# A change to a kernel

A Trainium2 kernel in Tile. Each change is traced through the code before it is run; then its result is given, and at the end why.

## The inputs

From the reference program:

~~~python
kernel_name = 'mk_gnn_preln_d2_gnn_r8_45eb65'
~~~

The reference program's inputs, by name, type and shape:

~~~text
x: float32 [12500, 64]
src: int32 [200000]
dst: int32 [200000]
edge_attr_64: float32 [200000, 64]
L0_gnn_W1l: float32 [64, 64]
L0_gnn_W1r: float32 [64, 64]
L0_gnn_b1: float32 [64]
L0_gnn_W2l: float32 [64, 64]
L0_gnn_W2r: float32 [64, 64]
L0_gnn_b2: float32 [64]
L1_gnn_W1: float32 [192, 64]
L1_gnn_b1: float32 [64]
L1_gnn_W2: float32 [64, 64]
L1_gnn_b2: float32 [64]
~~~

## The kernel

This version passes the check below. Parts that the changes do not touch are left out, as marked.

~~~python
from contextlib import ExitStack
from itertools import chain, zip_longest
import concourse.bass as bass
import concourse.tile as tile
from concourse import mybir
from concourse._compat import with_exitstack
from concourse.masks import make_identity
FT = mybir.dt.float32
BF = mybir.dt.bfloat16
I32 = mybir.dt.int32
AF = mybir.ActivationFunctionType
OP = mybir.AluOpType
AX = mybir.AxisListType
P = 128
def find_blocks(tc, work, psum, begin_i, bad, dst, nb, blk, win):
    nc = tc.nc
    E = dst.shape[0]
    R = 80
    C = E // R
    F = 500
    d = work.tile([R, C], I32, name="find_d")
    nc.sync.dma_start(d, dst.rearrange("(r c) -> r c", c=C))
    n = work.tile([R, 2], I32, name="find_n")
# ... lines 24 to 28 left out
    down = work.tile([R, C], BF, name="find_down")
# ... lines 30 to 32 left out
    flags = work.tile([R, 1], FT, name="find_flags")
    nc.vector.tensor_reduce(flags, down, AX.X, OP.max)
    yield
    q = work.tile([R, C], I32, name="find_q")
    nc.vector.tensor_scalar(q, d, blk.bit_length() - 1, None, op0=OP.arith_shift_right)
    yield
    qb = work.tile([R, C], BF, name="find_qb")
    nc.vector.tensor_copy(qb, q)
    yield
    ids_i = work.tile([R, nb], I32, name="find_ids_i")
    nc.gpsimd.iota(ids_i, pattern=[[1, nb]], base=0, channel_multiplier=0)
    ids = work.tile([R, nb], FT, name="find_ids")
    nc.vector.tensor_copy(ids, ids_i)
    own_i = work.tile([R, 1], I32, name="find_own_i")
    nc.gpsimd.iota(own_i, pattern=[[0, 1]], base=0, channel_multiplier=1)
    own = work.tile([R, 1], FT, name="find_own")
    nc.vector.tensor_copy(own, own_i)
    first = work.tile([R, 1], FT, name="find_first")
    nc.vector.tensor_copy(first, q[:, 0:1])
    less = work.tile([R, nb], FT, name="find_less")
    nc.vector.tensor_scalar(less, ids, first, None, op0=OP.is_gt)
    ones = work.tile([R, R], FT, name="find_ones")
    nc.vector.memset(ones, 1.0)
    pn = psum.tile([R, nb], FT, name="find_pn")
    nc.tensor.matmul(pn, ones, less, start=True, stop=True)
    yield
    pick = work.tile([R, nb], BF, name="find_pick")
    nc.vector.tensor_scalar(pick, pn, -1.0, own, op0=OP.add, op1=OP.is_equal)
    pm = psum.tile([nb, 1], FT, name="find_pm")
    nc.tensor.matmul(pm, less, ones[:, 0:1], start=True, stop=True)
    row = work.tile([nb, C], FT, name="find_row")
    for k in range(0, C, F):
        yield
        pr = psum.tile([nb, F], FT, name="find_pr", bufs=2)
# ... lines 67 to 69 left out
    s = work.tile([nb, 3], FT, name="find_s")
# ... lines 71 to 74 left out
    ident = work.tile([P, P], FT, name="find_ident")
    make_identity(nc, ident)
    pt = psum.tile([1, P], FT, name="find_pt")
# ... lines 78 to 80 left out
    line = work.tile([1, nb + 1], FT, name="find_line")
    nc.vector.tensor_scalar(line[:, 0:nb], pt[:, 0:nb], 0.0, None, op0=OP.max)
    nc.vector.memset(line[:, nb:], float(E))
    begin = work.tile([1, nb], FT, name="find_begin")
    nc.vector.tensor_scalar(begin, line[:, 0:nb], float(E - win), None, op0=OP.min)
    nc.vector.tensor_copy(begin_i, begin)
    many = work.tile([1, nb], FT, name="find_many")
# ... lines 88 to 90 left out
    pf = psum.tile([1, P], FT, name="find_pf")
    nc.tensor.transpose(pf[:, :R], flags, ident[:R, :R])
    yield
    f = work.tile([1, 1], FT, name="find_f")
# ... lines 95 to 115 left out
):
    nc = tc.nc
    N, D = x.shape
    E = src.shape[0]
    BLK = 2 * P
    NB = -(-N // BLK)
    NP = NB * BLK
    FULL = N // BLK
    REST = N - FULL * BLK
    CH = 7
# ... lines 126 to 128 left out
    T = 34
    TG = T // 2
    WIN = P * T
    S = P
    J = 4
    BJ = 11
    EARLY = J * BJ
    LATE = NB - EARLY
    assert LATE > 0
    order = [[B for j in range(J) for B in range(j, EARLY, J)], [*range(EARLY, NB)]]
    place = {B: (n, f) for n, o in enumerate(order) for f, B in enumerate(o)}
    def table_of(B):
        return (B % J, BJ, B // J) if B < EARLY else (J, LATE, B - EARLY)
    G = 4
    G3 = 8
    PART = 16
    consts = ctx.enter_context(tc.tile_pool(name="consts", bufs=1))
    dram = ctx.enter_context(tc.tile_pool(name="dram", bufs=1, space=bass.MemoryType.DRAM))
    begin_i = consts.tile([1, NB], I32, name="begin_i")
    bad = consts.tile([1, 1], FT, name="bad")
    first = ExitStack()
    first_in = first.enter_context(tc.tile_pool(name="first_in", bufs=1))
    xs_all = [first_in.tile([P, CH, 2, D], FT, name=f"xs{s}") for s in range(NB // CH)]
# ... lines 152 to 159 left out
    find_work = first.enter_context(tc.tile_pool(name="find", bufs=1))
    find_psum = first.enter_context(tc.tile_pool(name="find_ps", bufs=1, space=bass.MemoryType.PSUM))
    finding = find_blocks(tc, find_work, find_psum, begin_i, bad, dst, NB, BLK, WIN)
    next(finding)
    tb = consts.tile([P, NB, 2, D3], BF, name="tb")
    ZW = BJ * D
    ZB = -(-ZW // D3)
    nc.vector.memset(tb[:, NB - ZB:], 0.0)
    zero = tb[:, NB - ZB:].rearrange("p b h d -> p (b h d)").bitcast(FT)[:, :ZW]
    ident = consts.tile([P, P], FT, name="ident")
    make_identity(nc, ident)
    ident_b = consts.tile([P, P], BF, name="ident_b")
    nc.vector.tensor_copy(ident_b, ident)
    local = consts.tile([P, 2, P, 2], BF, name="local")
    every = consts.tile([P, 2 * P], BF, name="every")
    nid = consts.tile([P, 2], FT, name="nid")
    with tc.tile_pool(name="ints", bufs=1) as ints:
        local_i = ints.tile([P, 2, P, 2], I32, name="local_i")
# ... lines 178 to 180 left out
        nid_i = ints.tile([P, 2], I32, name="nid_i")
# ... lines 182 to 184 left out
    wsr = consts.tile([P, 2, 2, D], FT, name="wsr")
    we = consts.tile([P, 2, D], FT, name="we")
    wo = consts.tile([P, 2, D], FT, name="wo")
# ... lines 188 to 190 left out
    with tc.tile_pool(name="raw", bufs=1) as raws, \
            tc.tile_pool(name="raw_ps", bufs=1, space=bass.MemoryType.PSUM) as raw_ps:
        for n, (l, r) in enumerate(((w1l, w1r), (w2l, w2r))):
            raw = raws.tile([D, 2, D], FT, name=f"wraw{n}")
            nc.scalar.dma_start(raw[:, 0], l)
            nc.scalar.dma_start(raw[:, 1], r)
            p = raw_ps.tile([P, D], FT, name="pW", bufs=2)
            nc.tensor.transpose(p, raw.rearrange("o a d -> o (a d)"), ident[:D, :D])
            w = consts.tile([P, D], FT, name=f"wcat{n}")
# ... lines 200 to 206 left out
    for n, b in enumerate((b1, b2, lb1, lb2)):
        t = consts.tile([P, D], FT, name=f"bias{n}")
        nc.scalar.dma_start(t, b.partition_broadcast(P))
        bias.append(t)
    terms = [dram.tile([S * NB * b, D], FT, name=f"terms{j}") for j, b in enumerate([BJ] * J + [LATE])]
    srow_b = dram.tile([NB, NB * S], BF, name="srow_b")
    srow_k = [dram.tile([NB, len(o) * S], BF, name=f"srow_k{n}") for n, o in enumerate(order)]
    drow_k = [dram.tile([NB, len(o) * S], BF, name=f"drow_k{n}") for n, o in enumerate(order)]
    sums_mem = dram.tile([NB * P, 2 * W3], FT, name="sums_mem")
    x2_mem = dram.tile([NP, D], FT, name="x2_mem")
    b_mem = dram.tile([NP, D3], BF, name="b_mem")
    def zeros(tables):
        n = 2
        for k in range(0, NB, n):
            m = min(n, NB - k)
            for j in tables:
                w = (BJ if j < J else LATE) * D
                nc.sync.dma_start(terms[j].rearrange("(p n r) d -> p n (r d)", p=P, n=NB)[:, k:k + m],
                                  zero[:, :w].unsqueeze(1).to_broadcast([P, m, w]))
                yield
    clearing = zeros(range(2))
    ta = consts.tile([P, NB, 2, D3], BF, name="ta")
    CELLS = NB * NB
    scol_at = [0, NB * EARLY + NB * EARLY % 2]
    SCOLS = scol_at[1] + NB * LATE
    scol = consts.tile([P, SCOLS + 1], BF, name="scol")
    dcol = consts.tile([P, CELLS + 1], BF, name="dcol")
    nc.vector.memset(scol, 0.0)
    pos_late = consts.tile([P, LATE, T], I32, name="pos_late")
    nc.vector.memset(dcol[:, CELLS:], 0.0)
    RB = 5
    rcnt = consts.tile([P, NB, 2], FT, name="rcnt")
    def of_block(ap, B):
        return ap[B * BLK:(B + 1) * BLK].rearrange("(p h) d -> p h d", h=2)
    def node_rows(ap, B, sb):
        if B < FULL:
            return of_block(ap, B), sb
        return ap[FULL * BLK:N].rearrange("(p h) d -> p h d", h=2), sb[:REST // 2]
    def bc(ap, n):
        return ap.unsqueeze(len(ap.shape)).to_broadcast([*ap.shape, n])
    def rows(b, n):
        return b.unsqueeze(1).to_broadcast([P, n, D])
    def layernorm_relu(work, o, v, n):
        st = work.tile([P, 3, n], FT, name=f"ln_st{n}")
        nc.vector.tensor_reduce(st[:, 0], v, AX.X, OP.add)
        nc.vector.tensor_scalar(st[:, 0], st[:, 0], 1.0 / D, None, op0=OP.mult)
        xc = work.tile([P, n, D], FT, name=f"ln_xc{n}")
        nc.vector.tensor_sub(xc, v, bc(st[:, 0], D))
        yield
        sq = work.tile([P, n, D], FT, name=f"ln_sq{n}")
# ... lines 257 to 267 left out
    def three(work, o, v, sub):
        n = v.shape[1]
        r = work.tile([P, n, D], FT, name=f"three_r{n}", bufs=3)
        nc.scalar.copy(o[:, :, 0:D], v)
        yield
        sub(r, v, o[:, :, 0:D])
        yield
        nc.scalar.copy(o[:, :, D:2 * D], r)
        yield
        sub(o[:, :, 2 * D:], r, o[:, :, D:2 * D])
    def edge_terms(work, psum, groups, ITEMS, U):
# ... lines 279 to 282 left out
        def load(blocks, t0, m):
            n = len(blocks)
            e = work.tile([P, ITEMS, 2 * D], FT, name="edges")
            for i, B in enumerate(blocks):
                s = nc.sync.value_load(begin_i[0:1, B:B + 1], min_val=0, max_val=E - WIN)
                a = edge[bass.ds(s, WIN)].rearrange("(p t) d -> p t d", t=T)
                nc.sync.dma_start(e[:, i * m:(i + 1) * m].rearrange("p c d -> p (c d)"),
                                  a[:, 2 * t0:2 * (t0 + m)].rearrange("p t d -> p (t d)"))
            return e
        def scatter(o, unit):
            for h in range(2):
                for c, (B, tg, _) in enumerate(unit):
                    assert sorted_blocks() > B
                    t = 2 * tg + h
                    j, n, _ = table_of(B)
                    nc.gpsimd.indirect_dma_start(
                        out=terms[j][:], out_offset=bass.IndirectOffsetOnAxis(
                            ap=pos_of(B)[:, t:t + 1], axis=0),
                        in_=o[:, c, h], in_offset=None,
# ... lines 302 to 304 left out
        before = iter(())
        ahead = load(*loads[0])
        for at, (blocks, t0, m) in enumerate(loads):
# ... lines 308 to 310 left out
            for u, unit in enumerate(units):
                k = len(unit)
                pt = psum.tile([P, 4, P], FT, name="pE")
# ... lines 314 to 318 left out
                et = work.tile([P, U, P], FT, name="edges_t", bufs=2 if U == 4 else 1)
# ... lines 320 to 324 left out
                pm = psum.tile([P, 4, 2, D], FT, name="pE")
# ... lines 326 to 333 left out
                o = work.tile([P, U, 2, D], FT, name="terms_o", bufs=3 if U == 4 else 2)
# ... lines 335 to 337 left out
        for _ in before:
            pass
    class Beside:
        def __init__(self, steps, pace):
            self.steps, self.pace, self.due = steps, pace, 0.0
        def passed(self, us):
            self.due += us
            while self.due >= self.pace and self.steps is not None:
                self.due -= self.pace
                if next(self.steps, self) is self:
                    self.steps = None
        def rest(self):
            while self.steps is not None:
                self.passed(self.pace)
    class Line:
        def __init__(self):
            self.all = []
        def tick(self, new=None):
            if new is not None:
                self.all.append(new)
            self.all = [g for g in self.all if next(g, self) is not self]
        def tick_behind(self, new):
            next(new)
            self.tick()
            self.all.append(new)
        def finish(self):
            while self.all:
                self.tick()
    def features():
        def some(work, s):
            h = work.tile([P, 2 * CH, D], FT, name="h1", bufs=3)
            yield from layernorm_relu(work, h, xs_all[s].rearrange("p b h d -> p (b h) d"), 2 * CH)
            yield from three(work, ta[:, s * CH:(s + 1) * CH].rearrange("p b h d -> p (b h) d"), h,
                             nc.gpsimd.tensor_sub)
        with tc.tile_pool(name="in", bufs=3) as work:
            line = Line()
            for s in range(NB // CH):
                line.tick(some(work, s))
                next(finding, None)
                line.tick()
                next(finding, None)
            while line.all:
                line.tick()
                next(finding, None)
            for _ in finding:
                pass
    for _ in clearing:
        pass
    features()
    first.close()
    clearing = chain(zeros(range(2, J)), zeros([J]))
    psum_x = ctx.enter_context(tc.tile_pool(name="psum_x", bufs=1, space=bass.MemoryType.PSUM))
    terms_in = ExitStack()
    terms_work = terms_in.enter_context(tc.tile_pool(name="terms", bufs=2, side="right"))
    pos = terms_work.tile([P, EARLY, T], I32, name="pos", bufs=1)
    def pos_of(B):
        return pos[:, B] if B < EARLY else pos_late[:, B - EARLY]
    sorting = ExitStack()
    def made_cells(work, psum):
        def made(name, shape, dtype, pattern, base, mul):
            i = made_in.tile(shape, I32, name=f"{name}_i")
            nc.gpsimd.iota(i, pattern=pattern, base=base, channel_multiplier=mul)
            o = work.tile(shape, dtype, name=name, bufs=1)
            nc.vector.tensor_copy(o, i)
            return o
        with tc.tile_pool(name="made", bufs=1, side="right") as made_in:
# ... lines 404 to 406 left out
            own = work.tile([P, NB, 2], BF, name="own", bufs=1)
            diag_i = made_in.tile([P, NB, 2], I32, name="diag_i")
            nc.gpsimd.iota(diag_i, pattern=[[1, NB], [0, 2]], base=0, channel_multiplier=-1)
            nc.vector.tensor_scalar(own, diag_i, 0.0, None, op0=OP.is_equal)
            gap_i = made_in.tile([P, P], I32, name="gap_i")
            nc.gpsimd.iota(gap_i, pattern=[[1, P]], base=0, channel_multiplier=-1)
            lead = work.tile([P, P], BF, name="lead", bufs=1)
            nc.vector.tensor_scalar(lead, gap_i, 0.0, None, op0=OP.is_gt)
            gap = made_in.tile([P, P], BF, name="gap")
            nc.vector.tensor_scalar(gap, ident, -float(S), None, op0=OP.mult)
            nc.vector.tensor_add(lead, lead, gap)
        ones = work.tile([P, P], BF, name="ones", bufs=1)
        nc.vector.memset(ones, 1.0)
        before = [work.tile([NB, T + 2], BF, name=f"before{n}", bufs=1) for n in range(2)]
        for b in before:
            nc.vector.memset(b, 0.0)
        flat_ones = work.tile([NB, T], FT, name="flat_ones", bufs=1)
        nc.vector.memset(flat_ones, 1.0)
        most = work.tile([NB, 1], FT, name="most", bufs=1)
        nc.vector.memset(most, 0.0)
        batch = {}
        def edges_in(B0, queue):
            B1 = B0 + CH
            i = work.tile([P, 2, CH, T], I32, name="ids_i", bufs=1)
            for B in range(B0, B1):
                s = queue.value_load(begin_i[0:1, B:B + 1], min_val=0, max_val=E - WIN)
                for n, ap in enumerate((src, dst)):
                    queue.dma_start(i[:, n, B - B0], ap[bass.ds(s, WIN)].rearrange("(p t) -> p t", t=T))
            for _ in range(4):
                yield
            kv, slo, dlo = (work.tile([P, CH, T], BF, name=n) for n in ("kv", "slo", "dlo"))
            f = work.tile([P, 2, CH, T], FT, name="ids_f", bufs=1)
# ... lines 439 to 443 left out
            hi = work.tile([P, CH, T], I32, name="ids_hi", bufs=1)
# ... lines 445 to 451 left out
        def pairs(a):
            return a.rearrange("p (g c) -> p g c", c=2)
        def mid(a, n):
            return a.unsqueeze(2).to_broadcast([a.shape[0], a.shape[1], n, 2])
        def lead_(a, n):
            return a.unsqueeze(1).to_broadcast([a.shape[0], n, a.shape[1], 2])
        def flat(a):
            return a.rearrange("p g k c -> p g (k c)")
        def sort(B):
            kv, slo, dlo = batch[B]
            v = work.tile([P, TG, 3, NB, 2], BF, name="hot3", bufs=1)
            nc.vector.tensor_tensor(v[:, :, 0], mid(pairs(kv), NB), lead_(kexp, TG), op=OP.is_equal)
            yield
            many = psum.tile([P, 512], FT, name="pX")
# ... lines 466 to 472 left out
            w = work.tile([NB, TG, NB, 2], BF, name="wide", bufs=1)
            nc.vector.tensor_mul(w, mid(pairs(b[:, 0:T]), NB), lead_(own[:NB], TG))
            nc.vector.tensor_max(most, most, b[:, T:T + 1])
            r = work.tile([P, TG, NB, 2], BF, name="ranks", bufs=1)
            for n, g0 in enumerate(range(0, TG, 5)):
                yield
                g1 = min(g0 + 5, TG)
                p = psum.tile([P, 512], FT, name="pX")
# ... lines 481 to 492 left out
            rank = work.tile([P, T], FT, name="rank", bufs=1)
            nc.vector.tensor_reduce(pairs(rank), r[:, :, 0:k].rearrange("p g k c -> p g c k"), AX.X, OP.min)
            rb = work.tile([P, T], BF, name="rank_b", bufs=1)
            nc.vector.tensor_scalar(rb, rank, float(S), None, op0=OP.add)
            halves = []
            for g0, g1 in ((0, (TG + 1) // 2), ((TG + 1) // 2, TG)):
                yield
                hot = work.tile([P, (TG + 1) // 2, S, 2], BF, name="hot_r")
# ... lines 501 to 503 left out
            p = psum.tile([P, 512], FT, name="pX")
            for g0, g1, hot in halves:
# ... lines 506 to 510 left out
                if g0 == 0:
                    j, n, f = table_of(B)
                    q = work.tile([P, T], FT, name="pos_f", bufs=1)
# ... lines 514 to 516 left out
            o = work.tile([2 * NB, S], BF, name="rows_o")
# ... lines 518 to 520 left out
            F = len(order[n])
# ... lines 522 to 524 left out
            p = psum.tile([P, 512], FT, name="pX")
# ... lines 526 to 531 left out
        for _ in edges_in(0, nc.scalar):
            pass
        coming = iter(())
        for B in range(NB):
# ... lines 536 to 542 left out
        p = psum.tile([P, 512], FT, name="pX")
        nc.tensor.transpose(p[0:1, :NB], most, ident[:NB, :NB])
        flag = work.tile([1, 1], FT, name="flag", bufs=1)
# ... lines 546 to 548 left out
    STEPS = 13
    sorted_to = [0]
    def sorted_blocks():
        return sorted_to[0] // STEPS
    sorter = made_cells(sorting.enter_context(tc.tile_pool(name="cells", bufs=2, side="right")), psum_x)
    while sorted_blocks() < 1:
        next(sorter)
    def sort_to(a):
        while sorter is not None and sorted_to[0] < STEPS * (1 + min((a + 4) / 14, 1 + (a + 12) / NB)):
            if next(sorter, sorter) is sorter:
                break
    groups = [[q, q + 1] for q in range(0, 3 * J, J)] + [[q + 2, q + 3] for q in range(0, 3 * J, J)]
    groups += [[*range(q, q + J)] for q in range(3 * J, EARLY, J)]
    beside = Beside(edge_terms(terms_work, psum_x, groups, 12, 4), 4.15)
    def wait_rows(work, name, mem, c0, c1):
        t = work.tile([P, PART * S], BF, name=name)
        flat = mem.rearrange("a b -> (a b)")
        nc.sync.dma_start(t[:, :(c1 - c0) * S], flat[c0 * S:c1 * S].partition_broadcast(P))
        return t
    def turned(work, name, r, n):
        o = work.tile([P, 2, PART * S], BF, name=name)
        def steps():
            for h in range(2):
                nc.vector.tensor_scalar(o[:, h, :n * S], r[:, :n * S], nid[:, h:h + 1], None, op0=OP.is_equal)
                yield
        return o, steps()
    def hot(work, cols, bufs, g=G):
        o = work.tile([P, g // 2, 2 * P, 2], BF, name="hot", bufs=bufs)
        n = cols.shape[1] // 2
        nc.vector.tensor_tensor(
            o[:, :n],
            cols.rearrange("p (g c) -> p g c", c=2).unsqueeze(2).to_broadcast([P, n, 2 * P, 2]),
            local.rearrange("p h q c -> p (h q) c").unsqueeze(1).to_broadcast([P, n, 2 * P, 2]),
            op=OP.is_equal)
        return o
    class Sums:
        def __init__(self, psum):
            self.psum, self.acc = psum, {}
        def add(self, o, r, a, z, done, row=NB, q=None):
            for i in range(a, z):
                c, (B, k) = i - a, divmod(i, row)
                if k == 0:
                    self.acc[B] = self.psum.tile([P, 2, 2 * P], FT, name="acc")
                n = 2 * o.shape[1]
                for h in range(2):
                    lt = (o[:, c // 2, h * P:(h + 1) * P, c % 2] if c < n else
                          q[:, c - n, h * P:(h + 1) * P])
                    nc.tensor.matmul(self.acc[B][:, h, :W3], lt, r[:, c, 0:W3],
                                     start=k + h == 0, stop=k == row - 1 and h == 1,
                                     skip_group_check=True)
                if k == row - 1:
                    done(B, self.acc.pop(B))
    turn = [0]
    def rows_with_one(pool):
        made = [pool.tile([P, G, W3 + 1], BF, name=f"rows{n}", bufs=1) for n in range(RB)]
        for r in made:
            nc.vector.memset(r[:, :, D3:], 1.0)
        def next_rows():
            turn[0] += 1
            return made[turn[0] % RB]
        return next_rows
    def parts(g, cells=CELLS):
        for c0 in range(0, cells, PART):
            c1 = min(c0 + PART, cells)
            yield c0, c1, [(a, min(a + g, c1)) for a in range(c0, c1, g)]
    def even(a, z):
        return slice(a, z + (z - a) % 2)
    psum = ctx.enter_context(tc.tile_pool(name="sums_ps", bufs=2, space=bass.MemoryType.PSUM))
    sums = Sums(psum)
    layers = ExitStack()
    gather = layers.enter_context(tc.tile_pool(name="gather_ps", bufs=4, space=bass.MemoryType.PSUM))
    work = layers.enter_context(tc.tile_pool(name="layers", bufs=2))
    next_rows = rows_with_one(work)
    line = Line()
    second = [None]
    def conv(layer, table, w, b, finish, B, acc):
        yield
        v = work.tile([P, 2, W3], FT, name="sums")
        nc.scalar.copy(v, acc[:, :, :W3])
        yield
        m = work.tile([P, 2, 2, D], FT, name="both")
# ... lines 630 to 634 left out
        if layer == 0:
            c = work.tile([P, 2], FT, name="cnt")
# ... lines 637 to 639 left out
        yield
        for h in range(2):
            nc.tensor.transpose(acc[:, h, :P], m[:, h].rearrange("p a d -> p (a d)"), ident)
        ct = work.tile([P, 2, P], FT, name="both_t")
        nc.scalar.copy(ct, acc[:, :, :P])
        yield
        for h in range(2):
            nc.tensor.matmul(acc[:, h, P:P + D], ct[:, h], w, start=True, stop=True)
        o = work.tile([P, 2, D], FT, name="conv")
# ... lines 649 to 651 left out
    def after_conv1(B, o):
        g = work.tile([P, 2, D], FT, name="g", bufs=3)
        nc.scalar.activation(g, o, AF.Relu)
        yield from three(work, tb[:, B], g, nc.vector.tensor_sub)
    def after_conv2(B, o):
        v = second[0].tile([P, 2, D], FT, name="x2", bufs=3)
# ... lines 658 to 664 left out
        h = second[0].tile([P, 2, D], FT, name="h2")
# ... lines 666 to 668 left out
        pt = psum_x.tile([P, 4, P], FT, name="pX")
        nc.tensor.transpose(pt[:, 0], h.rearrange("p h d -> p (h d)"), ident)
        ht = second[0].tile([P, P], FT, name="h2_t")
        nc.scalar.copy(ht, pt[:, 0])
        yield
        po = psum_x.tile([P, 4, P], FT, name="pX")
        nc.tensor.matmul(po[:, 0:2], ht, wsr, start=True, stop=True)
        ab = second[0].tile([P, 2, 2, D], FT, name="ab", bufs=3)
# ... lines 677 to 679 left out
        last = gathered[0] > B
        b = tb[:, B] if last else second[0].tile([P, 2, D3], BF, name="b_out", bufs=3)
        if last:
            present.add(B)
        for _ in zip_longest(three(second[0], ta[:, B], ab[:, 0], nc.vector.tensor_sub),
                             three(second[0], b, ab[:, 1], nc.vector.tensor_sub)):
# ... lines 686 to 690 left out
    def some_cells(layer, t, c0, a, z):
# ... lines 692 to 694 left out
        for c in range(0, n, 2):
            m = min(2, n - c)
            p = gather.tile([P, 512], FT, name="got")
# ... lines 698 to 710 left out
        for B, acc in full:
            yield from conv(layer, table, wcat[layer], bias[layer],
                            (after_conv1, after_conv2)[layer], B, acc)
    def ahead(todo, load, turn):
        loaded = [load(p) for p in todo[:2]]
        made = {0: turn(todo[0], loaded[0])}
        for _ in made[0][1]:
            pass
        for i, p in enumerate(todo):
            if i + 2 < len(todo):
                loaded.append(load(todo[i + 2]))
            if i + 1 < len(todo):
                made[i + 1] = turn(todo[i + 1], loaded[i + 1])
            yield p, made[i][0], made[i + 1][1] if i + 1 < len(todo) else iter(())
            if i + 1 < len(todo):
                for _ in made[i + 1][1]:
                    pass
    gathered, stored, present = [0], set(), set()
    def again():
        new = [B for B in range(gathered[0]) if B in stored and B not in present]
        if new and (len(new) >= CH or not line.all):
            B0 = new[0]
            B1 = next(B for B in range(B0, NB + 1) if B not in new or B == B0 + CH)
            nc.sync.dma_start(tb[:, B0:B1],
                              b_mem[B0 * BLK:B1 * BLK].rearrange("(b p h) d -> p b h d", p=P, h=2))
            present.update(range(B0, B1))
            return True
    def sources(layer, c0, c1):
        assert sorted_blocks() > (c1 - 1) // NB
        return wait_rows(work, "srow", srow_b, c0, c1)
    todo = [(layer, *p) for layer in range(2) for p in parts(G)]
    sort_to(0)
    filled = 0
    for (layer, c0, c1, part), t, coming in ahead(
            todo, lambda p: sources(*p[:3]),
            lambda p, r: turned(work, "turned", r, p[2] - p[1])):
        for a, z in part:
            line.tick(some_cells(layer, t, c0, a, z))
            if layer == 0:
                sort_to(z)
                while filled < z:
                    filled += 8
                    next(clearing, None)
            next(coming, None)
            beside.passed((z - a) * (1.1, 0.9)[layer])
            if layer:
                gathered[0] = max(z - (CELLS - NB), 0)
                again()
        if layer == 0 and c1 == CELLS:
# ... lines 760 to 762 left out
            second[0] = layers.enter_context(tc.tile_pool(name="second", bufs=2))
# ... lines 764 to 770 left out
    work = ctx.enter_context(tc.tile_pool(name="last", bufs=2))
    gather = ctx.enter_context(tc.tile_pool(name="last_ps", bufs=2, space=bass.MemoryType.PSUM))
    late_in = ExitStack()
    late_work = late_in.enter_context(tc.tile_pool(name="late", bufs=2, side="right"))
    beside = Beside(edge_terms(late_work, psum_x, [[B] for B in order[1]], 8, 2), 7.0)
    def keep(K, acc):
        v = late_work.tile([P, 2, W3], FT, name="sums")
        nc.scalar.copy(v, acc[:, :, :W3])
        nc.sync.dma_start(sums_mem[K * P:(K + 1) * P], v.rearrange("p h w -> p (h w)"))
    KB = 3
    kept = {}
    def kept_sums(K):
        for K0 in (K - K % KB, K - K % KB + KB):
            n = min(KB, NB - K0)
            if n > 0 and K0 not in kept:
                v = finals.tile([P, KB, 2, W3], FT, name="kept")
                nc.sync.dma_start(v[:, :n].rearrange("p k h w -> p k (h w)"),
                                  sums_mem[K0 * P:(K0 + n) * P].rearrange("(k p) w -> p k w", p=P))
                xv = finals.tile([P, KB, 2, D], FT, name="x2", bufs=4)
                nc.sync.dma_start(xv[:, :n],
                                  x2_mem[K0 * BLK:(K0 + n) * BLK].rearrange("(k p h) d -> p k h d", p=P, h=2))
                kept[K0] = v, xv
        return kept[K - K % KB]
    def last_sums(K, acc):
        v, _ = kept_sums(K)
        k = K % KB
        nc.vector.tensor_add(v[:, k], acc[:, :, :W3], v[:, k])
        if k == KB - 1 or K == NB - 1:
            f = final(K - k, k + 1, *kept.pop(K - k))
            next(f)
            line.all.append(f)
    def final(K0, n, v, o):
        v, o = v[:, :n], o[:, :n]
        c = finals.tile([P, 3, KB, 2], FT, name="cnt")[:, :, :n]
        nc.vector.tensor_scalar(c[:, 0], v[:, :, :, D3], 1.0, None, op0=OP.max)
        nc.vector.reciprocal(c[:, 1], c[:, 0])
        nc.vector.tensor_scalar(c[:, 2], v[:, :, :, D3], 1.0, None, op0=OP.min)
        m = finals.tile([P, KB, 2, D], FT, name="mean")[:, :n]
        nc.vector.tensor_add(m, v[:, :, :, 0:D], v[:, :, :, D:2 * D])
        nc.vector.tensor_add(m, m, v[:, :, :, 2 * D:D3])
        nc.vector.tensor_mul(m, m, bc(c[:, 1], D))
        nc.vector.tensor_mul(v[:, :, :, 0:D], bias[3].unsqueeze(1).unsqueeze(1).to_broadcast([P, n, 2, D]),
                             bc(c[:, 2], D))
        nc.vector.tensor_add(o, o, v[:, :, :, 0:D])
        yield
        yield
        pt = psum_x.tile([P, 4, P], FT, name="pX")
        for k in range(n):
            nc.tensor.transpose(pt[:, k], m[:, k].rearrange("p h d -> p (h d)"), ident)
        mt = finals.tile([P, KB, P], FT, name="m_t")
        nc.scalar.copy(mt[:, :n], pt[:, :n])
        yield
        po = psum_x.tile([P, 4, 2, D], FT, name="pX")
        for k in range(n):
            nc.tensor.matmul(po[:, k], mt[:, k], wo, start=True, stop=True)
        nc.vector.tensor_add(o, o, po[:, :n])
        for k in range(n):
            a, t = node_rows(out, K0 + k, o[:, k])
            nc.sync.dma_start(a, t)
    hbuf = [work.tile([P, G3, W3 + 1], FT, name=f"hidden{n}", bufs=1) for n in range(3)]
    for t in hbuf:
        nc.vector.memset(t[:, :, D3:], 1.0)
    def upper(t):
        return t.bitcast(BF).rearrange("p g (w c) -> p g w c", c=2)[:, :, :, 1]
    def messages(last, e, less, p, ts, td, c0, a, z):
        n = z - a
        F = len(order[last])
        for c in range(n):
            K, f = divmod(a + c, F)
            B = order[last][f]
            at = slice((a - c0 + c) * S, (a - c0 + c + 1) * S)
            for i, (lt, rt) in enumerate(((ts[:, 0, at], ta[:, K, 0]), (ts[:, 1, at], ta[:, K, 1]),
                                          (td[:, 0, at], tb[:, B, 0]), (td[:, 1, at], tb[:, B, 1]))):
                nc.tensor.matmul(p[:, c], lt, rt[:, 0:2 * D], start=i == 0, stop=False, skip_group_check=True)
                nc.tensor.matmul(p[:, c, 0:D], lt, rt[:, 2 * D:], start=False, stop=i == 3, skip_group_check=True)
        yield
        y = work.tile([P, G3, D], FT, name="y", bufs=2)
        nc.vector.tensor_add(y[:, :n], p[:, :n, 0:D], e[:, a - c0:z - c0])
        nc.vector.tensor_add(y[:, :n], p[:, :n, D:], y[:, :n])
        turn[0] += 1
        w = hbuf[turn[0] % len(hbuf)]
        nc.scalar.activation(w[:, :n, 0:D], y[:, :n], AF.Relu)
        for i in range(2):
            j = slice(i * D, i * D + D)
            nc.gpsimd.tensor_sub(w[:, :n, (i + 1) * D:(i + 2) * D], w[:, :n, j], upper(w)[:, :n, j])
        k = min(n, G3 // 2)
        o = hot(work, scol[:, even(scol_at[last] + a, scol_at[last] + a + k)], 3, G3 // 2)
        q = None
        if n > k:
            q = work.tile([P, G3 // 2, 2 * P], BF, name="hot_a", bufs=3)
            for c in range(k, n):
                nc.scalar.activation(q[:, c - k], every, AF.Abs, bias=less[:, a - c0 + c:a - c0 + c + 1])
            nc.scalar.activation(q[:, :n - k], q[:, :n - k], AF.Relu, bias=1.0, scale=-2.0)
        yield
        sums.add(o, upper(w), a, z, (keep, last_sums)[last], F, q)
    line = Line()
    def edges_of(last, c0, c1):
        assert not last or beside.steps is None
        e = work.tile([P, PART, D], FT, name="terms_in", bufs=3)
        less = work.tile([P, PART], FT, name="less", bufs=3)
        nc.vector.tensor_scalar(less[:, :c1 - c0], scol[:, scol_at[last] + c0:scol_at[last] + c1], -1.0, None,
                                op0=OP.mult)
        i = c0
        while i < c1:
            K, f = divmod(i, len(order[last]))
            j, b, at = table_of(order[last][f])
            n = min(c1 - i, b - at)
            nc.sync.dma_start(
                e[:, i - c0:i - c0 + n].rearrange("p b d -> p (b d)"),
                terms[j].rearrange("(s k b) d -> s k (b d)", k=NB, b=b)[:, K, at * D:(at + n) * D])
            i += n
        return e, less
    def turned_both(p, r):
        last, c0, c1 = p[:3]
        e, less = edges_of(last, c0, c1)
        n = c1 - c0
        ts, s = turned(work, "turned", r[0], n)
        td, d = turned(work, "turned_d", r[1], n)
        return (e, less, ts, td), chain(s, d)
    for (last, c0, c1, part), (e, less, ts, td), coming in ahead(
            [(last, *p) for last in range(2) for p in parts(G3, NB * len(order[last]))],
            lambda p: tuple(wait_rows(work, n, r[p[0]], p[1], p[2])
                            for n, r in (("srow", srow_k), ("drow", drow_k))), turned_both):
        if last and c0 == PART:
            late_in.close()
            finals = ctx.enter_context(tc.tile_pool(name="finals", bufs=2, side="right"))
        for a, z in part:
            p = gather.tile([P, G3, 2 * D], FT, name="got")
            line.tick_behind(messages(last, e, less, p, ts, td, c0, a, z))
            for _ in range(2):
                next(coming, None)
            if not last:
                beside.passed(z - a)
        if not last and c1 + PART >= NB * EARLY:
            beside.rest()
    line.finish()
    bad_out = dram.tile([1, 1], I32, name="bad_out")
    bad_i = consts.tile([1, 1], I32, name="bad_i")
# ... lines 909 to 911 left out
def general_path(tc, x, src, dst, edge, w1l, w1r, b1, w2l, w2r, b2, lw1, lb1, lw2, lb2, out):
    nc = tc.nc
    N, D = x.shape
    E = src.shape[0]
    Q = 125
    EC, NC = E // Q, N // Q
    assert EC * Q == E and NC * Q == N
    SP_ROWS = N + P
    W = D + 1
    with ExitStack() as ctx:
        keep = ctx.enter_context(tc.tile_pool(name="g_keep", bufs=1))
        work = ctx.enter_context(tc.tile_pool(name="g_work", bufs=1))
        dram = ctx.enter_context(tc.tile_pool(name="g_dram", bufs=1, space=bass.MemoryType.DRAM))
        psum = ctx.enter_context(tc.tile_pool(name="g_psum", bufs=1, space=bass.MemoryType.PSUM))
        ident = keep.tile([P, P], FT, name="g_ident")
        make_identity(nc, ident)
        before_i = keep.tile([P, P], I32, name="g_before_i")
        nc.gpsimd.iota(before_i, pattern=[[-1, P]], base=0, channel_multiplier=1)
        before = keep.tile([P, P], FT, name="g_before")
        nc.vector.tensor_scalar(before, before_i, 0, None, op0=OP.is_gt)
        spare_i = keep.tile([P, 1], I32, name="g_spare_i")
        nc.gpsimd.iota(spare_i, pattern=[[0, 1]], base=N, channel_multiplier=1)
        spare = keep.tile([P, 1], FT, name="g_spare")
        nc.vector.tensor_copy(spare, spare_i)
        ids = {}
        for name, ap in (("src", src), ("dst", dst)):
            t = keep.tile([Q, EC], I32, name=f"g_{name}")
            nc.sync.dma_start(t, ap.rearrange("(q c) -> q c", c=EC))
            ids[name] = t
        ones = keep.tile([Q, 1], FT, name="g_ones")
        nc.vector.memset(ones, 1.0)
        zeros = keep.tile([Q, W], FT, name="g_zeros")
        nc.vector.memset(zeros, 0.0)
        def transposed(o, a):
            m = a.shape[0]
            p = psum.tile([P, P], FT, name="g_pt")
            nc.tensor.transpose(p[:D, :m], a, ident[:m, :m])
            nc.vector.tensor_copy(o, p[:D, :m])
        weights = []
        for n, w in enumerate((w1l, w1r, w2l, w2r)):
            raw = work.tile([D, D], FT, name="g_raw")
            nc.sync.dma_start(raw, w)
            t = keep.tile([D, D], FT, name=f"g_w{n}")
            transposed(t, raw)
            weights.append(t)
        for n, w in enumerate((lw1[0:D], lw1[D:2 * D], lw1[2 * D:3 * D], lw2)):
            t = keep.tile([D, D], FT, name=f"g_lw{n}")
# ... lines 959 to 962 left out
        for n, b in enumerate((b1, b2, lb1, lb2)):
            t = keep.tile([Q, D], FT, name=f"g_bias{n}")
            nc.sync.dma_start(t, b.partition_broadcast(Q))
            bias.append(t)
        tab = {k: dram.tile([N, D], FT, name=f"g_{k}") for k in ("h", "g", "x2", "a", "b")}
        sums = [dram.tile([SP_ROWS, W], FT, name=f"g_sum{k}") for k in range(3)]
        def rows(ap, i):
            return ap.rearrange("(c q) d -> c q d", q=Q)[bass.ds(i, 1)].rearrange("c q d -> (c q) d")
        def load(ap, i, name):
            t = work.tile([Q, ap.shape[1]], FT, name=name)
            nc.sync.dma_start(t, rows(ap, i))
            return t
        def times(pairs):
            turned = []
            for k, (a, _) in enumerate(pairs):
                t = work.tile([D, Q], FT, name=f"g_turned{k}")
                transposed(t, a)
                turned.append(t)
            p = psum.tile([Q, D], FT, name="g_pm")
            for k, (_, w) in enumerate(pairs):
                nc.tensor.matmul(p, turned[k], w, start=k == 0, stop=k == len(pairs) - 1)
            return p
        def layernorm_relu(o, v):
            st = work.tile([Q, 3], FT, name="g_st")
            xc = work.tile([Q, D], FT, name="g_xc")
            sq = work.tile([Q, D], FT, name="g_sq")
# ... lines 989 to 997 left out
        def column(name, c, dtype):
            t = work.tile([Q, 1], dtype, name=f"g_{name}_{dtype.name if hasattr(dtype, 'name') else str(dtype)[-3:]}")
            nc.vector.tensor_copy(t, ids[name][:, bass.ds(c, 1)])
            return t
        def take(table, idx, name):
            t = work.tile([Q, D], FT, name=name)
            nc.gpsimd.indirect_dma_start(
                out=t[:, :], out_offset=None, in_=table[:],
                in_offset=bass.IndirectOffsetOnAxis(ap=idx[:, :], axis=0))
            return t
        def add_rows(table, key, c, r):
            f = column(key, c, FT)
            pi = psum.tile([Q, Q], FT, name="g_pi")
            nc.tensor.transpose(pi, f.to_broadcast([Q, Q]), ident[:Q, :Q])
            sel = work.tile([Q, Q], FT, name="g_sel")
            nc.vector.tensor_scalar(sel, pi, f, None, op0=OP.is_equal)
            m = work.tile([Q, Q], FT, name="g_selm")
            nc.vector.tensor_mul(m, sel, before[:Q, :Q])
            st = work.tile([Q, 2], FT, name="g_adds")
# ... lines 1017 to 1020 left out
            idx = work.tile([Q, 1], I32, name="g_addi")
            nc.vector.tensor_copy(idx, st[:, 1:2])
            pa = psum.tile([Q, W], FT, name="g_pa")
            nc.tensor.matmul(pa, sel, r, start=True, stop=True)
            pay = work.tile([Q, W], FT, name="g_pay")
# ... lines 1026 to 1029 left out
        with tc.For_i(0, NC, 1) as i:
            v = load(x, i, "g_v")
            h = work.tile([Q, D], FT, name="g_h_t")
# ... lines 1033 to 1039 left out
        def sage(table, total, w_l, w_r, b, finish):
            with tc.For_i(0, EC, 1) as c:
                r = work.tile([Q, W], FT, name="g_r")
# ... lines 1043 to 1046 left out
            with tc.For_i(0, NC, 1) as i:
                v = load(total[0:N], i, "g_total")
                h = load(table, i, "g_v")
                k = work.tile([Q, 2], FT, name="g_cnt")
                nc.vector.tensor_scalar(k[:, 0:1], v[:, D:], 1.0, None, op0=OP.max)
                nc.vector.reciprocal(k[:, 1:2], k[:, 0:1])
                m = work.tile([Q, D], FT, name="g_mean")
                nc.vector.tensor_scalar(m, v[:, :D], k[:, 1:2], None, op0=OP.mult)
                p = times(((m, w_l), (h, w_r)))
                o = work.tile([Q, D], FT, name="g_conv")
                nc.vector.tensor_add(o, p, b)
                finish(i, o)
        def first(i, o):
            g = work.tile([Q, D], FT, name="g_h_t")
            nc.scalar.activation(g, o, AF.Relu)
            nc.sync.dma_start(rows(tab["g"], i), g)
        def second(i, o):
# ... lines 1064 to 1066 left out
            h = work.tile([Q, D], FT, name="g_h_t")
            layernorm_relu(h, v)
            for k, w in (("a", ws), ("b", wd)):
                p = times(((h, w),))
                t = work.tile([Q, D], FT, name="g_out_t")
# ... lines 1072 to 1078 left out
        with tc.For_i(0, EC, 1) as c:
            e = work.tile([Q, D], FT, name="g_edge")
# ... lines 1081 to 1086 left out
            r = work.tile([Q, W], FT, name="g_r")
# ... lines 1088 to 1090 left out
        with tc.For_i(0, NC, 1) as i:
            v = load(sums[2][0:N], i, "g_total")
            x2 = load(tab["x2"], i, "g_v")
            k = work.tile([Q, 3], FT, name="g_cnt")
# ... lines 1095 to 1097 left out
            m = work.tile([Q, D], FT, name="g_mean")
            nc.vector.tensor_scalar(m, v[:, :D], k[:, 1:2], None, op0=OP.mult)
            p = times(((m, wo),))
            o = work.tile([Q, D], FT, name="g_conv")
# ... lines 1102 to 1105 left out
def kernel_body(tc, *args):
    with tc.manual_schedule():
        bad = fast_path(tc, *args)
    nc = tc.nc
    with tc.tile_pool(name="which", bufs=1) as pool:
        t = pool.tile([1, 1], I32, name="bad_t")
        nc.sync.dma_start(t, bad)
        again = nc.values_load(t[0:1, 0:1], min_val=0, max_val=1)
    with tc.If(again != 0):
        general_path(tc, *args)
_INS = ['x', 'src', 'dst', 'edge_attr_64', 'L0_gnn_W1l', 'L0_gnn_W1r', 'L0_gnn_b1', 'L0_gnn_W2l',
        'L0_gnn_W2r', 'L0_gnn_b2', 'L1_gnn_W1', 'L1_gnn_b1', 'L1_gnn_W2', 'L1_gnn_b2']
_OUTS = [((12500, 64), 'float32')]
def kernel(**inputs):
# ... lines 1120 to 1126 left out
    for name in _INS:
        a = _np.ascontiguousarray(inputs[name])
        arrays[f"in_{name}_dram"] = a
        args.append(nc.dram_tensor(f"in_{name}_dram", a.shape, _mybir.dt.from_np(a.dtype), kind="ExternalInput").ap())
    for i, (shape, dtype) in enumerate(_OUTS):
        dt = _mybir.dt.from_np(_np.dtype(dtype))
        args.append(nc.dram_tensor(f"out_{i}_dram", shape, dt, kind="ExternalOutput").ap())
# ... lines 1134 to 1136 left out
    got = tuple(r.results[0][f"out_{i}_dram"] for i in range(len(_OUTS)))
    return got[0]
~~~

## The check

Each version is built for the chip and then run in the instruction-level simulator with its race detector on. The run must end, and the outputs must be finite and agree with the reference within bounds. A version can fail by a data race, a semaphore race, a deadlock, NaN or inf, wrong values, a read of memory that it has not written, or a refusal by the build. The simulator fills memory that was never written with NaN and refuses most reads of bytes that still belong to an earlier tile. Tile gives a tile its slot at its first write; tiles of one tag take their slots in the order in which the code first writes them, while other ready work may be reordered; a deadlock over slots is found when the kernel is built.

## Change 1, to the kernel above

~~~diff
--- before.py
+++ after.py
@@ -135,10 +135,16 @@
     EARLY = J * BJ
     LATE = NB - EARLY
     assert LATE > 0
-    order = [[B for j in range(J) for B in range(j, EARLY, J)], [*range(EARLY, NB)]]
+    LJ = 3
+    order = [[B for j in range(J) for B in range(j, EARLY, J)],
+             [B for j in range(LJ) for B in range(EARLY + j, NB, LJ)]]
     place = {B: (n, f) for n, o in enumerate(order) for f, B in enumerate(o)}
     def table_of(B):
-        return (B % J, BJ, B // J) if B < EARLY else (J, LATE, B - EARLY)
+        if B < EARLY:
+            return B % J, BJ, B // J
+        i, j = divmod(B - EARLY, LJ)
+        return J + j, len(range(j, LATE, LJ)), i
+    table_rows = [BJ] * J + [len(range(j, LATE, LJ)) for j in range(LJ)]
     G = 4
     G3 = 8
     PART = 16
@@ -208,7 +214,7 @@
         t = consts.tile([P, D], FT, name=f"bias{n}")
         nc.scalar.dma_start(t, b.partition_broadcast(P))
         bias.append(t)
-    terms = [dram.tile([S * NB * b, D], FT, name=f"terms{j}") for j, b in enumerate([BJ] * J + [LATE])]
+    terms = [dram.tile([S * NB * b, D], FT, name=f"terms{j}") for j, b in enumerate(table_rows)]
     srow_b = dram.tile([NB, NB * S], BF, name="srow_b")
     srow_k = [dram.tile([NB, len(o) * S], BF, name=f"srow_k{n}") for n, o in enumerate(order)]
     drow_k = [dram.tile([NB, len(o) * S], BF, name=f"drow_k{n}") for n, o in enumerate(order)]
@@ -219,11 +225,14 @@
         n = 2
         for k in range(0, NB, n):
             m = min(n, NB - k)
+            if k + m == NB:
+                cleared.update(tables)
             for j in tables:
-                w = (BJ if j < J else LATE) * D
+                w = table_rows[j] * D
                 nc.sync.dma_start(terms[j].rearrange("(p n r) d -> p n (r d)", p=P, n=NB)[:, k:k + m],
                                   zero[:, :w].unsqueeze(1).to_broadcast([P, m, w]))
                 yield
+    cleared = set()
     clearing = zeros(range(2))
     ta = consts.tile([P, NB, 2, D3], BF, name="ta")
     CELLS = NB * NB
@@ -295,6 +304,7 @@
                     assert sorted_blocks() > B
                     t = 2 * tg + h
                     j, n, _ = table_of(B)
+                    assert j in cleared
                     nc.gpsimd.indirect_dma_start(
                         out=terms[j][:], out_offset=bass.IndirectOffsetOnAxis(
                             ap=pos_of(B)[:, t:t + 1], axis=0),
@@ -385,7 +395,7 @@
         pass
     features()
     first.close()
-    clearing = chain(zeros(range(2, J)), zeros([J]))
+    clearing = chain(zeros(range(2, J)), zeros(range(J, J + LJ)))
     psum_x = ctx.enter_context(tc.tile_pool(name="psum_x", bufs=1, space=bass.MemoryType.PSUM))
     terms_in = ExitStack()
     terms_work = terms_in.enter_context(tc.tile_pool(name="terms", bufs=2, side="right"))
@@ -432,7 +442,7 @@
                 s = queue.value_load(begin_i[0:1, B:B + 1], min_val=0, max_val=E - WIN)
                 for n, ap in enumerate((src, dst)):
                     queue.dma_start(i[:, n, B - B0], ap[bass.ds(s, WIN)].rearrange("(p t) -> p t", t=T))
-            for _ in range(4):
+            for _ in range(12):
                 yield
             kv, slo, dlo = (work.tile([P, CH, T], BF, name=n) for n in ("kv", "slo", "dlo"))
             f = work.tile([P, 2, CH, T], FT, name="ids_f", bufs=1)
@@ -557,9 +567,8 @@
         while sorter is not None and sorted_to[0] < STEPS * (1 + min((a + 4) / 14, 1 + (a + 12) / NB)):
             if next(sorter, sorter) is sorter:
                 break
-    groups = [[q, q + 1] for q in range(0, 3 * J, J)] + [[q + 2, q + 3] for q in range(0, 3 * J, J)]
-    groups += [[*range(q, q + J)] for q in range(3 * J, EARLY, J)]
-    beside = Beside(edge_terms(terms_work, psum_x, groups, 12, 4), 4.15)
+    groups = [[*range(q, q + J)] for q in range(0, EARLY, J)]
+    beside = Beside(edge_terms(terms_work, psum_x, groups, 12, 4), 4.07)
     def wait_rows(work, name, mem, c0, c1):
         t = work.tile([P, PART * S], BF, name=name)
         flat = mem.rearrange("a b -> (a b)")
@@ -583,12 +592,13 @@
         return o
     class Sums:
         def __init__(self, psum):
-            self.psum, self.acc = psum, {}
+            self.psum, self.acc, self.third = psum, {}, None
         def add(self, o, r, a, z, done, row=NB, q=None):
             for i in range(a, z):
                 c, (B, k) = i - a, divmod(i, row)
                 if k == 0:
-                    self.acc[B] = self.psum.tile([P, 2, 2 * P], FT, name="acc")
+                    pool, name = (self.third, "pE") if self.third and B % 3 == 2 else (self.psum, "acc")
+                    self.acc[B] = pool.tile([P, 2, 2 * P], FT, name=name)
                 n = 2 * o.shape[1]
                 for h in range(2):
                     lt = (o[:, c // 2, h * P:(h + 1) * P, c % 2] if c < n else
@@ -637,6 +647,7 @@
             nc.vector.tensor_scalar(c, v[:, :, D3], 1.0, None, op0=OP.max)
             nc.vector.reciprocal(rcnt[:, B], c)
         nc.vector.tensor_mul(m[:, :, 0], m[:, :, 0], bc(rcnt[:, B], D))
+        yield
         yield
         for h in range(2):
             nc.tensor.transpose(acc[:, h, :P], m[:, h].rearrange("p a d -> p (a d)"), ident)
@@ -749,10 +760,11 @@
             if layer == 0:
                 sort_to(z)
                 while filled < z:
-                    filled += 8
+                    filled += 3
                     next(clearing, None)
             next(coming, None)
-            beside.passed((z - a) * (1.1, 0.9)[layer])
+            if layer or a >= 150:
+                beside.passed((z - a) * (1.1, 0.9)[layer])
             if layer:
                 gathered[0] = max(z - (CELLS - NB), 0)
                 again()
@@ -772,7 +784,7 @@
     gather = ctx.enter_context(tc.tile_pool(name="last_ps", bufs=2, space=bass.MemoryType.PSUM))
     late_in = ExitStack()
     late_work = late_in.enter_context(tc.tile_pool(name="late", bufs=2, side="right"))
-    beside = Beside(edge_terms(late_work, psum_x, [[B] for B in order[1]], 8, 2), 7.0)
+    beside = Beside(edge_terms(late_work, psum_x, [[*range(B, min(B + LJ, NB))] for B in range(EARLY, NB, LJ)], 9, 2), 7.0)
     def keep(K, acc):
         v = late_work.tile([P, 2, W3], FT, name="sums")
         nc.scalar.copy(v, acc[:, :, :W3])
@@ -798,7 +810,8 @@
         if k == KB - 1 or K == NB - 1:
             f = final(K - k, k + 1, *kept.pop(K - k))
             next(f)
-            line.all.append(f)
+            closing.append(f)
+    closing = []
     def final(K0, n, v, o):
         v, o = v[:, :n], o[:, :n]
         c = finals.tile([P, 3, KB, 2], FT, name="cnt")[:, :, :n]
@@ -813,16 +826,16 @@
                              bc(c[:, 2], D))
         nc.vector.tensor_add(o, o, v[:, :, :, 0:D])
         yield
-        yield
         pt = psum_x.tile([P, 4, P], FT, name="pX")
         for k in range(n):
             nc.tensor.transpose(pt[:, k], m[:, k].rearrange("p h d -> p (h d)"), ident)
+        yield
         mt = finals.tile([P, KB, P], FT, name="m_t")
         nc.scalar.copy(mt[:, :n], pt[:, :n])
-        yield
         po = psum_x.tile([P, 4, 2, D], FT, name="pX")
         for k in range(n):
             nc.tensor.matmul(po[:, k], mt[:, k], wo, start=True, stop=True)
+        yield
         nc.vector.tensor_add(o, o, po[:, :n])
         for k in range(n):
             a, t = node_rows(out, K0 + k, o[:, k])
@@ -862,8 +875,11 @@
                 nc.scalar.activation(q[:, c - k], every, AF.Abs, bias=less[:, a - c0 + c:a - c0 + c + 1])
             nc.scalar.activation(q[:, :n - k], q[:, :n - k], AF.Relu, bias=1.0, scale=-2.0)
         yield
-        sums.add(o, upper(w), a, z, (keep, last_sums)[last], F, q)
+        while summed:
+            last_sums(*summed.pop(0))
+        sums.add(o, upper(w), a, z, (keep, lambda *a: summed.append(a))[last], F, q)
     line = Line()
+    summed = []
     def edges_of(last, c0, c1):
         assert not last or beside.steps is None
         e = work.tile([P, PART, D], FT, name="terms_in", bufs=3)
@@ -887,6 +903,7 @@
         ts, s = turned(work, "turned", r[0], n)
         td, d = turned(work, "turned_d", r[1], n)
         return (e, less, ts, td), chain(s, d)
+    under_way = None
     for (last, c0, c1, part), (e, less, ts, td), coming in ahead(
             [(last, *p) for last in range(2) for p in parts(G3, NB * len(order[last]))],
             lambda p: tuple(wait_rows(work, n, r[p[0]], p[1], p[2])
@@ -894,9 +911,17 @@
         if last and c0 == PART:
             late_in.close()
             finals = ctx.enter_context(tc.tile_pool(name="finals", bufs=2, side="right"))
+            sums.third = psum_x
         for a, z in part:
+            if under_way is not None:
+                next(under_way, None)
+            under_way = closing.pop(0) if closing else None
+            if under_way is not None:
+                next(under_way)
             p = gather.tile([P, G3, 2 * D], FT, name="got")
             line.tick_behind(messages(last, e, less, p, ts, td, c0, a, z))
+            if under_way is not None:
+                next(under_way)
             for _ in range(2):
                 next(coming, None)
             if not last:
@@ -904,6 +929,11 @@
         if not last and c1 + PART >= NB * EARLY:
             beside.rest()
     line.finish()
+    while summed:
+        last_sums(*summed.pop(0))
+    for f in chain([under_way] if under_way is not None else [], closing):
+        for _ in f:
+            pass
     bad_out = dram.tile([1, 1], I32, name="bad_out")
     bad_i = consts.tile([1, 1], I32, name="bad_i")
     nc.vector.tensor_copy(bad_i, bad)
~~~

### Trace

1. Hunks in order.
- `order[1]`, `table_of`, `table_rows`: late blocks spread over `LJ = 3` DRAM tables.
- `terms`: seven tables.
- `zeros`: width from `table_rows`, new set `cleared`.
- `scatter`: `assert j in cleared`.
- `clearing`: tables 2, 3, then 4 to 6.
- `edges_in`: 12 yields for 4.
- `groups`: all of four blocks, pace 4.07.
- `Sums`: every third `acc` from `psum_x` under tag "pE".
- `conv`: one more yield while `acc` is held.
- First loop: clearing every 3 cells, `beside` in layer 0 only from `a >= 150`.
- Late `edge_terms`: groups of three, ITEMS 9.
- `last_sums`, `final`, `messages`, last loop, tail: lists `summed` and `closing`, variable `under_way`; yields moved around the "pX" tiles.

2. Numbers. N = 12500, BLK = 256, NB = 49, EARLY = 44, LATE = 5, CELLS = 2401. `order[1]` = [44, 47, 45, 48, 46]. `table_of`: 44→(4,2,0), 47→(4,2,1), 45→(5,2,0), 48→(5,2,1), 46→(6,1,0). `table_rows` = [11,11,11,11,2,2,1], which agrees. Widths 128 and 64 fit in ZW = 704.

3. Does `edges_of` read the right rows? With last = 1, F = 5: f=0 gives b=2, at=0, n=2 (44, 47); f=2 gives two rows of table 5; f=4 gives one row of table 6. A part starting at f=1 (i=16) gives at=1, n=1. Each run stays inside its table and follows `order[1]`. The position formula in `sort` takes `j, n, f = table_of(B)`, and `place` is rebuilt from `order`; the arithmetic is left out. `pos_late[:, B - EARLY]` is indexed by block, untouched by the order.

4. Are tables cleared before the scatter? `zeros` makes 25 trips of k. `zeros(range(2, J))` yields 50 times; `cleared.update` runs at next number 49. At one next per 3 cells that is filled past 144, so z = 148. `beside.passed` starts at a = 152, when z = 156 and 52 nexts are done, so tables 2 and 3 are wholly traced first. Tables 4 to 6 need 75 more, 125 in all, done by z = 376, far inside layer 0 and before `tb[:, NB - ZB:]`, the source `zero`, is written by `after_conv1` of the last blocks. The assert holds with both last DMAs traced.

5. Does `assert sorted_blocks() > B` hold in `scatter`? At z = 156, `sort_to` aims at 13·(1 + min(11.4, 4.43)) = 70.6, so 5 blocks, enough for group [0..3]. The later pace is 1.1/4.07 = 0.27 steps a cell against one block sorted per 49 cells. All 44 blocks of `groups` are spread over (2249·1.1 + 2401·0.9)/4.07 ≈ 1139 steps, about 26 a block, that is 96 cells a block in layer 0. The scatter runs at half the sorter's rate, if the step count per unit (left out) is what the pace was tuned for.

6. Twelve yields in `edges_in`. STEPS = 13 steps per block; how `coming` is advanced lies in left-out lines 536 to 542. With CH = 7 blocks per batch there are 91 steps from one batch to the next, against 12 yields. `ids_i` (bufs=1) is only read later.

7. Extra yield in `conv`: do two "acc" slots (`sums_ps`, bufs=2) suffice? A block lasts 49 cells, about 12 ticks at G = 4. `conv` uses `acc` last at the matmul and the left-out lines 649 to 651, now about five yields after `done`. The acc of B+2 is first written 12 ticks later, so acc B is released in trace order long before.

8. Unit sizes. TG = 17 pairs. Early groups of 4 with ITEMS 12 existed before. Late groups [44,45,46] and [47,48] with ITEMS 9: three blocks of m = 3 fill `e[:, 0:9]`. The derivation of m is left out. The tile grows by one item of 512 bytes per buffer, 1 KiB at bufs=2; the pool total cannot be formed.

9. Deferred `last_sums`: who holds acc when? With F = 5 and G3 = 8, part [0,8) finishes K=0 and opens K=1; [8,16) finishes 1, 2 and opens 3. In `messages`, the drain `while summed` stands before `sums.add`, so blocks finished in one add are read at the start of the next. During add [8,16): K=0 was drained, 1 is open, 2 and 3 are allocated, and no reader of 1 is traced until the next drain. Three accumulators are live. With only two "acc" slots, K=3 would want the slot of K=1, whose reader comes later in trace.

10. Is `sums.third` set in time? `tick_behind` does `next(new)`, ticks the old generators, then appends. A `messages` generator runs its matmuls at its own part, the vector section one part later, and `sums.add` two parts later. So add [0,8) is traced in part a = 16, and add [8,16) in part a = 24. `sums.third = psum_x` is set at `c0 == PART`, before part a = 16. K=2 therefore goes to "pE", and 1 and 3 take the two "acc" slots. The last early adds (`keep`, row 44) are traced in parts a = 0 and 8 of the late pass and open no block with third set.

11. Middle trips. Any add touches at most three consecutive blocks (8 cells over rows of 5; 245 cells, parts aligned to 8). Three consecutive K hold exactly one with K % 3 == 2, so two "acc" and one "pE" are live. Add [16,24): 1, 2 drained, 3 done, 4 opened. Add [24,32): 3 drained, 4, 5 done, 6 opened: acc 4, pE 5, acc 6. Last add [240,245): K=48 alone, drained by the tail `while summed`. The shape [P, 2, 256] fp32 is 2 KiB, equal to the [P, 4, P] "pE" tile, so no bank is added. `beside.rest()` has finished all `edge_terms` use of "pE" before the late pass. The group flags `start=k + h == 0` apply to a whole fresh bank, as the Trainium skill, "PSUM — Partial Sum Buffer", requires of a first matmul.

12. `finals` is defined at c0 = 16; the first `last_sums` now runs in part a = 24. Defined before use.

13. `final` steps. `next(f)` in `last_sums` runs to yield 1. In the loop: pop and `next` (transposes into `pt`), after `tick_behind` a `next` (copy to `mt`, matmuls into `po`), next part a `next(under_way, None)` (add, DMA out, end). Three yields, four resumptions, all covered. The old `po` is read before the new `pt` is allocated, so at most `pt` and `po` of one final hold "pX"; the same two tiles in the same order as before. A final starts every 15 cells, about two parts, and is popped one part after it is appended, so `closing` does not pile up.

14. Slots in `finals` (bufs=2). "kept" for K0 is last read in the first section of `final`; `kept_sums(K0+3)` then loads K0+6 into that slot, traced afterwards even within one drain. "x2" has bufs=4 and lives to the output DMA two parts on: K0, K0+3, K0+6 live, three of four. "mean" is read one part after its write. In the tail, finals for K0 = 45 and 48: 47 finishes in add [232,240), 48 in the last; both may sit in `closing`, using two "mean" slots. The final of K0 = 42 was appended in part a = 240 and is not popped in the loop either. K=44 finishes in add [224,232), is drained in the generator of part 232, which runs in part 248, that is, inside `line.finish()`.

15. That needs counting. The last part is a = 240. There add [224,232) is traced and K=44 (cells 220 to 224) joins `summed`. In `line.finish()`, tick 1 drains 44, 45: `final(42)` writes "mean" number 1. Tick 2 drains 46, 47: `final(45)` writes number 2. The tail drain handles 48: `final(48)` allocates number 3. No transposes of `final(42)` are traced until the loop after it. Three "mean" tiles are live on two slots.

16. Is it a cycle? The third write waits for release of the first, whose readers are PE transposes traced later. These depend only on `m` of 42 and a "pX" slot. An `under_way` final(39): K=41 finishes in add [208,216) at part 224, drained at 232, popped at 240, leaving `po` unread; its DVE add is traced in the tail, after the blocked `tensor_add(m, ...)`. `fast_path` is called under `tc.manual_schedule()`. With trace order kept on DVE, `pt` of 42 can take the other "pX" slot if the tag has two, since `pt` of 39 was freed by a ScalarE copy. `psum_x` has bufs=1, yet banks count 2 acc + 4 got + pE + pX = 8 (last "got" is 2 banks × 2), so "pX" has one slot. Then `pt` of 42 needs `po` of 39 released by a DVE add queued behind the blocked "mean" write.

17. Weighing. The cycle is: DVE write of "mean" 3 → transposes of 42 → "pX" slot → DVE add of `po` of 39 → behind that write in manual order. It rests on the DVE order being fixed; reordering of ready work would break it. Other places close on printed lines. The forecast is a slot deadlock found at build, with a pass the main alternative.

Verdict before the run: it deadlocks (chance of passing: 42 in 100).

### Result

The version deadlocked.

~~~text
DeadlockException: Deadlock detected!
Tile pX_81768 (needed by I-81769, InstMatmult from kernel.py::831) is waiting for a slot of tag 'pX' (without tag= or offset=, a tile's tag is its name) of pool 'psum_x' (bufs=1); all of that tag's slots are held by pX_81682.
Tile mean_81758 (needed by I-81759, InstTensorTensor from kernel.py::822) is waiting for a slot of tag 'mean' (without tag= or offset=, a tile's tag is its name) of pool 'finals' (bufs=2); all of that tag's slots are held by mean_81691, mean_81736.
If the tiles on a line above must be live at the same time, raise bufs= for their tag or give some of them another tag.
  line 1164, in kernel: with _tile.TileContext(nc) as tc:
~~~

## Trying a fix

Steps 15 to 17 found this fault: `mean_81758` belongs to `final(48)`, `mean_81691` and `mean_81736` to 42 and 45, and `pX_81682` is the `po` of 39. `pX_81768` is 42's `pt`. The tail must finish `under_way` and `closing` before it drains `summed`.

~~~diff
--- before.py
+++ after.py
@@ -930,7 +930,11 @@
             beside.rest()
     line.finish()
+    for f in chain([under_way] if under_way is not None else [], closing):
+        for _ in f:
+            pass
+    closing.clear()
     while summed:
         last_sums(*summed.pop(0))
-    for f in chain([under_way] if under_way is not None else [], closing):
+    for f in closing:
         for _ in f:
             pass
~~~

The add of 39 now frees "pX" before any later "mean" write; 42 and 45 then run to their ends one after the other, so `final(48)` finds a released "mean" slot. Block 48 is still handled once, and no tile grows. In the loop, finals come at most one part apart and fit two slots. The remaining risk is a race or wrong value in the change's other hunks, which the build fault kept from running. Chance of passing: 80 in 100.

The patched version passed the check.

The run confirms that the moved loop breaks the cycle; the patched version was not run on a chip. It cures the fault and keeps every hunk, none of which was tested alone. The cause's "must" is too strong: finishing `under_way` first, or stepping finals during `line.finish()`, would serve by the printed lines. Lost is overlap of 48's first section with 42 and 45. In the forecast, "before any later "mean" write" holds for 48 alone, and "at most one part apart" should read one or two parts.

## Why change 1 failed

The rule is the message's: a tile waits until a slot of its tag is released. That the freeing `nc.vector.tensor_add(o, o, po[:, :n])` is not moved ahead of the blocked write on the same engine, under `tc.manual_schedule()`, is inferred from the result.

In the passing kernel each `final` sat in `line.all`, so `finish()` ticked it, and no yield separated the matmuls into `po` from the add.

On a chip. The build stops while the instructions are being ordered, so no program exists and nothing reaches a chip.

The trace in hindsight. Steps 15 and 16 decided it, and step 17 states the cycle the message shows. Step 14 holds three false claims. "K0 = 42 was appended in part a = 240": it is appended in the first tick of `line.finish()`, as step 15 corrects. "x2 … three of four" holds in the loop; in the tail 39, 42, 45 and 48 are live, four of four, which still fits.

Its claim that "mean" is read one part after its write also holds in the loop alone; in the tail the tiles of 42 and 45 are still unread when 48 writes. Step 13's "`closing` does not pile up" holds in the loop alone; in the failing tail it reaches three.

The message settles one slot for "pX"; the reordering doubt of step 17 is answered only by inference from the deadlock. Steps 3, 5, 6, 7 and 8 rested on left-out lines; the patched version leaves those places unchanged and passes. The words of step 17, "Other places close on printed lines", are therefore false.

To carry over. When a change moves generators off the shared line into lists stepped by the main loop, run the last trips and the drain by hand. Count the live tiles of each tag against bufs there. Where a write must wait for a slot, check that the chain of waits does not lead to an instruction traced behind that write on the same engine while the order is kept.
